# Biasing the accumulator-chain semaphores by one, and dropping the trivially true wait on the first mask unpack

A Trainium2 kernel in raw Bass, reviewed for correctness before it was run.

## The reference

~~~python
import numpy as np
import jax
import jax.numpy as jnp
def _softmax(x, axis=-1):
    return jax.nn.softmax(x, axis=axis)
def _gelu(x):
    return jax.nn.gelu(x, approximate=True)
def _silu(x):
    return jax.nn.silu(x)
def _sigmoid(x):
    return jax.nn.sigmoid(x)
def _layernorm(x, axis=-1, eps=1e-05):
    m = jnp.mean(x, axis=axis, keepdims=True)
    v = jnp.var(x, axis=axis, keepdims=True)
    return (x - m) / jnp.sqrt(v + eps)
def _scatter_add(tgt, idx, src, axis=0):
    return tgt.at[idx].add(src)
def _segment_sum(src, seg, n):
    return jax.ops.segment_sum(src, seg, n)
kernel_name = 'mk_adj_resnorm_d2_adj_r2_ba421a'
def setup_inputs(seed: int=0):
    np.random.seed(seed)
    _w = jnp.asarray
    def _rec_inputs():
        import jax
        import jax.numpy as jnp
        _gk = jax.random.key(seed)
        x = -0.0002928 + 1 * jax.random.normal(jax.random.fold_in(_gk, 1), (4096, 256), jnp.float32)
        _a = jax.random.bernoulli(jax.random.fold_in(_gk, 2), 0.00390625, (4096, 4096))
        _a = jnp.logical_or(_a, jnp.swapaxes(_a, -1, -2))
        _a = jnp.logical_or(_a, jnp.eye(4096, dtype=bool))
        _af = _a.astype(jnp.float32)
        adj = _af
        return (x, adj)
    x, adj = _rec_inputs()
    def _L0_gnn_setup():
        import jax, jax.numpy as jnp
        import numpy as np
        N = 4096
        F_IN = 256
        F_OUT = 256
        DENSITY = 0.01
        key = jax.random.key(seed)
        k_x, k_adj, k_w, k_b = jax.random.split(key, 4)
        input_features = jax.random.normal(k_x, (N, F_IN), dtype=jnp.float32)
        adj = (jax.random.uniform(k_adj, (N, N)) < DENSITY).astype(jnp.float32)
        idx = jnp.arange(N)
        adj = adj.at[idx, idx].set(1.0)
        W = jax.random.normal(k_w, (F_IN, F_OUT), dtype=jnp.float32) / np.sqrt(F_IN)
        b = jax.random.normal(k_b, (F_OUT,), dtype=jnp.float32) * 0.01
        return {'input_features': input_features, 'adj': adj, 'W': W, 'b': b}
    _L0_gnn_all = _L0_gnn_setup()
    _L0_gnn_in = {k: v for k, v in _L0_gnn_all.items() if k in ('W', 'b')}
    del _L0_gnn_all
    def _L1_gnn_setup():
        import jax, jax.numpy as jnp
        import numpy as np
        KAPPA = -1.0
        EPS = 1e-10
        N, D_IN, D_OUT = (4096, 256, 256)
        def _artan_k(x):
            sc = np.sqrt(-KAPPA)
            return jnp.arctanh(jnp.clip(sc * x, -1.0 + 1e-07, 1.0 - 1e-07)) / sc
        def _tan_k(x):
            sc = np.sqrt(-KAPPA)
            return jnp.tanh(sc * x) / sc
        def _clamp_abs(x, eps=EPS):
            return jnp.where(x >= 0, 1.0, -1.0) * jnp.maximum(jnp.abs(x), eps)
        def _norm(x):
            return jnp.sqrt(jnp.maximum(jnp.sum(x * x, axis=-1, keepdims=True), EPS * EPS))
        def mobius_matvec(W, x):
            x_norm = _norm(x)
            mx = x @ W
            mx_norm = _norm(mx)
            res = _tan_k(mx_norm / x_norm * _artan_k(x_norm)) * (mx / mx_norm)
            return jnp.where(mx_norm <= EPS, 0.0, res)
        def mobius_scalar_mul(r, x):
            x_norm = _norm(x)
            return _tan_k(r * _artan_k(x_norm)) * (x / x_norm)
        def weighted_midpoint_lincomb(A, X):
            gamma = jnp.maximum(2.0 / (1.0 + KAPPA * jnp.sum(X * X, axis=-1, keepdims=True)), 1e-15)
            denom = _clamp_abs(A @ (gamma - 1.0))
            nom = A @ (gamma * X)
            two_mean = nom / denom
            sq = jnp.sum(two_mean * two_mean, axis=-1, keepdims=True)
            a_mean = two_mean / (1.0 + jnp.sqrt(jnp.maximum(1.0 + KAPPA * sq, EPS)))
            alpha = jnp.sum(A, axis=-1, keepdims=True)
            return mobius_scalar_mul(alpha, a_mean)
        def logmap0(x):
            xn = _norm(x)
            return _artan_k(xn) * x / xn
        def expmap0(u):
            un = _norm(u)
            return _tan_k(un) * u / un
        key = jax.random.key(seed)
        k1, k2, k3 = jax.random.split(key, 3)
        X = jax.random.normal(k1, (N, D_IN), dtype=jnp.float32) * 0.001
        A_hat = jax.random.uniform(k2, (N, N), dtype=jnp.float32) / N
        W = jax.random.normal(k3, (D_IN, D_OUT), dtype=jnp.float32) * 0.01
        return {'X': X, 'A_hat': A_hat, 'W': W}
    _L1_gnn_all = _L1_gnn_setup()
    _L1_gnn_in = {k: v for k, v in _L1_gnn_all.items() if k in ('W',)}
    del _L1_gnn_all
    return {'x': x, 'adj': adj, 'L0_gnn_W': _L0_gnn_in['W'], 'L0_gnn_b': _L0_gnn_in['b'], 'L1_gnn_W': _L1_gnn_in['W']}
def reference(x, adj, L0_gnn_W, L0_gnn_b, L1_gnn_W):
    import jax
    import jax.numpy as jnp
    def _L0_gnn_ref(input_features, adj, W, b):
        import jax, jax.numpy as jnp
        import numpy as np
        N = 4096
        F_IN = 256
        F_OUT = 256
        DENSITY = 0.01
        A = (adj != 0).astype(input_features.dtype)
        hidden = input_features @ W + b
        deg = jnp.sum(A, axis=0)
        return A @ hidden / deg[:, None]
    def _L1_gnn_ref(X, A_hat, W):
        import jax, jax.numpy as jnp
        import numpy as np
        KAPPA = -1.0
        EPS = 1e-10
        N, D_IN, D_OUT = (4096, 256, 256)
        def _artan_k(x):
            sc = np.sqrt(-KAPPA)
            return jnp.arctanh(jnp.clip(sc * x, -1.0 + 1e-07, 1.0 - 1e-07)) / sc
        def _tan_k(x):
            sc = np.sqrt(-KAPPA)
            return jnp.tanh(sc * x) / sc
        def _clamp_abs(x, eps=EPS):
            return jnp.where(x >= 0, 1.0, -1.0) * jnp.maximum(jnp.abs(x), eps)
        def _norm(x):
            return jnp.sqrt(jnp.maximum(jnp.sum(x * x, axis=-1, keepdims=True), EPS * EPS))
        def mobius_matvec(W, x):
            x_norm = _norm(x)
            mx = x @ W
            mx_norm = _norm(mx)
            res = _tan_k(mx_norm / x_norm * _artan_k(x_norm)) * (mx / mx_norm)
            return jnp.where(mx_norm <= EPS, 0.0, res)
        def mobius_scalar_mul(r, x):
            x_norm = _norm(x)
            return _tan_k(r * _artan_k(x_norm)) * (x / x_norm)
        def weighted_midpoint_lincomb(A, X):
            gamma = jnp.maximum(2.0 / (1.0 + KAPPA * jnp.sum(X * X, axis=-1, keepdims=True)), 1e-15)
            denom = _clamp_abs(A @ (gamma - 1.0))
            nom = A @ (gamma * X)
            two_mean = nom / denom
            sq = jnp.sum(two_mean * two_mean, axis=-1, keepdims=True)
            a_mean = two_mean / (1.0 + jnp.sqrt(jnp.maximum(1.0 + KAPPA * sq, EPS)))
            alpha = jnp.sum(A, axis=-1, keepdims=True)
            return mobius_scalar_mul(alpha, a_mean)
        def logmap0(x):
            xn = _norm(x)
            return _artan_k(xn) * x / xn
        def expmap0(u):
            un = _norm(u)
            return _tan_k(un) * u / un
        XW = mobius_matvec(W, X)
        AXW = weighted_midpoint_lincomb(A_hat, XW)
        return expmap0(jax.nn.relu(logmap0(AXW)))
    x = _layernorm(x + _L0_gnn_ref(x, adj, L0_gnn_W, L0_gnn_b), axis=-1)
    x = _layernorm(x + _L1_gnn_ref(x, adj, L1_gnn_W), axis=-1)
    return x
_drawn_inputs = setup_inputs
def setup_inputs(seed=0):
    import zlib
    import numpy as np
    out = dict(_drawn_inputs(seed))
    spreads = {}
    factors = {'L0_gnn_b': 5.965}
    for name, (base, spread) in spreads.items():
        noise = np.random.default_rng([zlib.crc32(name.encode()), seed]).standard_normal(out[name].shape)
        drawn = base * np.exp(spread * noise) if base else spread * noise
        out[name] = jnp.asarray(drawn.astype(out[name].dtype))
    for name, factor in factors.items():
        out[name] = (out[name] * factor).astype(out[name].dtype)
    return out
~~~

## The kernel before

This version passed the check below.

~~~python
from contextlib import ExitStack
import concourse.bass as bass
from concourse import mybir
P = 128
N = 4096
F = 256
T = N // P
PAIRS = T // 2
KS = 8
CS = 4
KT = F // P
HALF = N // 2
BITS = 32
G = F + 2
F32 = mybir.dt.float32
F32R = mybir.dt.float32r
BF16 = mybir.dt.bfloat16
I32 = mybir.dt.int32
U8 = mybir.dt.uint8
U16 = mybir.dt.uint16
U32 = mybir.dt.uint32
ALU = mybir.AluOpType
ACT = mybir.ActivationFunctionType
LN_EPS = 1e-5
EPS = 1e-10
ATANH_MAX = 0.99999988079071044921875
SERIES_BELOW = 0.25
SERIES = [1.0 / (2 * n + 1) for n in range(9)]
def adj_resnorm(nc, x, adj, w0, bias, w1, out):
    x_rows = x.rearrange("(k w c) f -> w k (c f)", k=KS, c=CS)
    out_rows = out.rearrange("(k w c) f -> k w (c f)", k=KS, c=CS)
    adj_rows = adj.rearrange("(k w c) j -> k c w j", k=KS, c=CS)
    with ExitStack() as ctx:
        def sb(name, shape, dt):
            return ctx.enter_context(nc.sbuf_tensor(name, shape, dt))
        def psum(name, shape, dt):
            return ctx.enter_context(nc.psum_tensor(name, shape, dt))
        def sem(name):
            return ctx.enter_context(nc.semaphore(name))
        feats = sb("feats", [P, T, 2, G], F32R)
        bits = sb("bits", [P, 2, N], U16)
        nodes = sb("nodes", [P, T, F], F32)
        wide = sb("wide", [P, T * G], F32)
        mask = sb("mask", [P, 2, N], U8)
        colsum = sb("colsum", [P, N // 4], I32)
        planes = sb("planes", [P, BITS, 2 * P], U16)
        ones_zeros = sb("ones_zeros", [P, 2, BITS, P], F32R)
        fold4 = sb("fold4", [P, 512], I32)
        fold2 = sb("fold2", [P, 256], I32)
        packed = sb("packed", [P, 2, P], I32)
        w0_sb = sb("w0_sb", [P, KT, F], F32)
        w1_sb = sb("w1_sb", [P, KT, F], F32)
        bias_sb = sb("bias_sb", [P, F], F32)
        ident = sb("ident", [P, P], F32)
        ones_bf = sb("ones_bf", [P, 1], BF16)
        junk = sb("junk", [P, F], F32)
        stats = sb("stats", [P, 4, 6], F32)
        moments = sb("moments", [P, T, 2], F32)
        small = {n: sb(n, [P, T], F32) for n in (
            "half", "neg_half", "inv_deg", "var", "rstd", "x_ss", "mx_ss", "x_norm", "mx_norm",
            "v0", "v1", "v2", "v3", "arg", "fun", "atanh", "gamma1", "scale", "nom_ss", "inv_den",
            "coef", "u_ss")}
        pair_ss = sb("pair_ss", [P, 2], F32)
        group_moments = sb("group_moments", [P, CS, 2], F32)
        below = sb("below", [P, T], U32)
        scratch = planes[:, :, :].rearrange("p b i -> p (b i)")
        xT = scratch[:, 0:2 * 2 * F].bitcast(F32).rearrange("p (b f) -> p b f", b=2)
        hid = scratch[:, 4 * F:8 * F].bitcast(F32).rearrange("p (b f) -> p b f", b=2)
        x1_ring = scratch[:, 12 * F:16 * F].bitcast(F32).rearrange("p (b f) -> p b f", b=2)
        x_ring = nodes[:, 0:2 * CS, :]
        junk2 = scratch[:, 10 * F:12 * F].bitcast(F32)
        counts = scratch[:, 0:N].bitcast(BF16)
        chunks = wide[:, 0:4 * HALF].rearrange("p (q j) -> p q j", q=4)
        x_again = wide[:, 0:T * F].rearrange("p (t f) -> p t f", t=T)
        mx = x_again
        sums = wide[:, :].rearrange("p (t g) -> p t g", t=T)
        mask_words = mask[:, :, :].bitcast(I32)
        p_rows = psum("p_rows", [P, 2, 512], F32)
        p_dense = psum("p_dense", [P, 2, 512], F32)
        p_bits = psum("p_bits", [P, 512], F32)
        p_sums = psum("p_sums", [P, 2, 512], F32)
        p_deg = psum("p_deg", [P, 512], F32)
        w_landed = sem("w_landed")
        x_landed = [sem(f"x_landed{i}") for i in range(2)]
        xa_landed = sem("xa_landed")
        adj_landed = [sem(f"adj_landed{i}") for i in range(4)]
        const_ready = sem("const_ready")
        x_transposed = sem("x_transposed")
        xT_stored = sem("xT_stored")
        dense_done = sem("dense_done")
        dense_used = sem("dense_used")
        split_step = sem("split_step")
        chunk_masked = sem("chunk_masked")
        fold_step = sem("fold_step")
        packed_ready = sem("packed_ready")
        bytes_counted = sem("bytes_counted")
        bits_transposed = sem("bits_transposed")
        bits_stored = sem("bits_stored")
        unpacked = sem("unpacked")
        converted = sem("converted")
        product_done = sem("product_done")
        sums_stored = sem("sums_stored")
        counts_ready = sem("counts_ready")
        deg_done = sem("deg_done")
        wait_passed = sem("wait_passed")
        x1_ready = sem("x1_ready")
        mx_stored = sem("mx_stored")
        feats_ready = sem("feats_ready")
        ss_done = sem("ss_done")
        ss_kept = sem("ss_kept")
        nom_ss_done = sem("nom_ss_done")
        step = sem("step")
        loop_step = sem("loop_step")
        pow_arg = sem("pow_arg")
        pow_done = sem("pow_done")
        act_arg = sem("act_arg")
        act_done = sem("act_done")
        u_ready = sem("u_ready")
        u_ss_done = sem("u_ss_done")
        rows_out = sem("rows_out")
        out_stored = sem("out_stored")
        block = ctx.enter_context(nc.Block())
        @block.sync
        def _(sp):
            sp.dma_start(w0_sb[:, :, :], w0.rearrange("(k p) n -> p k n", p=P)).then_inc(w_landed, 16)
            sp.dma_start(bias_sb[:, :], bias.rearrange("(a n) -> a n", a=1).broadcast_to((P, F))).then_inc(w_landed, 16)
            sp.dma_start(w1_sb[:, :, :], w1.rearrange("(k p) n -> p k n", p=P)).then_inc(w_landed, 16)
            with sp.Fori(0, KS) as k:
                for c in range(CS):
                    for h in range(2):
                        q = 2 * (c % 2) + h
                        sp.wait_ge(chunk_masked, 2 * CS * k + 2 * c + h + 1)
                        sp.dma_start(chunks[:, q, :], adj_rows[bass.ds(k, 1), c, :, h * HALF:(h + 1) * HALF])\
                            .then_inc(adj_landed[q], 16)
            sp.wait_ge(chunk_masked, 4 + 2 * T)
            sp.dma_start(x_again.rearrange("p (k c) f -> p k (c f)", c=CS), x_rows).then_inc(xa_landed, 16)
            with sp.Fori(0, KS) as k:
                sp.wait_ge(rows_out, k + 1)
                sp.dma_start(out_rows[bass.ds(k, 1), :, :],
                             nodes[:, bass.ds(CS * k, CS), :].rearrange("p c f -> p (c f)")).then_inc(out_stored, 16)
            sp.wait_ge(out_stored, 16 * KS)
        @block.gpsimd
        def _(pool):
            pool.memset(ident[:, :], 0.0).then_inc(const_ready, 1)
            pool.wait_ge(const_ready, 1)
            pool.affine_select(out=ident[:, :], in_=ident[:, :], compare_op=ALU.not_equal, fill=1.0, base=0,
                               pattern=[[-1, P]], channel_multiplier=1).then_inc(const_ready, 1)
            pool.memset(ones_bf[:, :], 1.0).then_inc(const_ready, 1)
            pool.memset(small["half"][:, :], 0.5)
            pool.memset(small["neg_half"][:, :], -0.5)
            pool.memset(colsum[:, :], 0)
            pool.memset(feats[:, :, 0, F + 1:G].bitcast(F32), 1.0)
            pool.memset(feats[:, :, 1, F + 1:G].bitcast(F32), 0.0).then_inc(const_ready, 1)
            pool.wait_ge(const_ready, 4)
            pool.sem_inc(bytes_counted, 2)
            with pool.Fori(0, PAIRS) as v:
                for b in range(2):
                    pool.wait_ge(chunk_masked, 4 + 4 * v + 2 * b + 2)
                    pool.wait_ge(bytes_counted, 2 + 2 * v + b)
                    pool.tensor_tensor(colsum[:, :], colsum[:, :], mask_words[:, b, :], ALU.add)\
                        .then_inc(bytes_counted, 1)
            def power(n, dst, exponent):
                pool.wait_ge(pow_arg, n + 1)
                pool.tensor_tensor(dst[:, :], small["v0"][:, :], exponent[:, :], ALU.pow).then_inc(pow_done, 1)
            power(0, small["rstd"], small["neg_half"])
            power(1, small["x_norm"], small["half"])
            power(2, small["mx_norm"], small["half"])
            power(3, small["v1"], small["half"])
            power(4, small["v1"], small["half"])
            power(5, small["v1"], small["half"])
            power(6, small["v1"], small["half"])
            power(7, small["rstd"], small["neg_half"])
        @block.scalar
        def _(act):
            def load_x(k, par):
                act.dma_start(x_ring[:, par * CS:(par + 1) * CS, :].rearrange("p c f -> p (c f)"),
                              x_rows[:, bass.ds(k, 1), :]).then_inc(x_landed[par], 16)
            load_x(0, 0)
            load_x(1, 1)
            def store_xT(n, b):
                act.wait_ge(x_transposed, n + 1)
                act.wait_ge(dense_done, n + 1)
                act.activation(xT[:, b, :], p_rows[:, b, 0:F], ACT.Copy).then_inc(xT_stored, 1)
            def chunk(kk, last):
                for par in range(2):
                    for c in range(CS):
                        store_xT(8 * kk + 4 * par + c, c % 2)
                    if not last:
                        act.wait_ge(x_landed[par], 16 * (kk + 1))
                        load_x(2 * kk + 2 + par, par)
            with act.Fori(0, KS // 2 - 1) as kk:
                chunk(kk, False)
            chunk(KS // 2 - 1, True)
            def store_bits(v):
                act.wait_ge(bits_transposed, 2 + 2 * v + 2)
                act.activation(bits[:, :, bass.ds(2 * P * v, 2 * P)],
                               p_bits[:, 0:2 * P].bitcast(U16).rearrange("p (i h) -> p h i", h=2),
                               ACT.Copy).then_inc(bits_stored, 1)
            def convert(v, b):
                act.wait_ge(unpacked, v + 1)
                act.wait_ge(product_done, 2 * v + b + 1)
                act.activation(ones_zeros[:, b, :, :], planes[:, :, b * P:(b + 1) * P], ACT.Copy)\
                    .then_inc(converted, 1)
            def store_sums(n, dst, src):
                act.wait_ge(product_done, 2 + n + 1)
                act.activation(dst, src, ACT.Copy).then_inc(sums_stored, 1)
            def store0(s, b):
                store_sums(2 * s + b, nodes[:, bass.ds(2 * s + b, 1), :], p_sums[:, b, 0:F])
            def store1(s, b):
                act.wait_ge(product_done, 2 + T + 2 * s + b + 1)
                act.wait_ge(nom_ss_done, 2 * s + b)
                act.activation(junk[:, :], p_sums[:, b, 0:F], ACT.Square,
                               accum_out=small["nom_ss"][:, bass.ds(2 * s + b, 1)]).then_inc(nom_ss_done, 1)
                act.wait_ge(nom_ss_done, 2 * s + b + 1)
                store_sums(T + 2 * s + b, sums[:, bass.ds(2 * s + b, 1), :], p_sums[:, b, 0:G])
            store_bits(0)
            convert(0, 0)
            with act.Fori(0, PAIRS - 1) as s:
                convert(s, 1)
                store_bits(s + 1)
                convert(s + 1, 0)
                store0(s, 0)
                store0(s, 1)
            convert(PAIRS - 1, 1)
            store0(PAIRS - 1, 0)
            store0(PAIRS - 1, 1)
            act.wait_ge(counts_ready, 1)
            with act.Fori(0, PAIRS) as u:
                for b in range(2):
                    store_xT(T + 2 * u + b, b)
                    act.wait_ge(dense_done, 2 + T + 2 * u + b + 1)
                    act.activation(mx[:, bass.ds(2 * u + b, 1), :], p_dense[:, b, 0:F], ACT.Copy)\
                        .then_inc(mx_stored, 1)
                    act.activation(junk[:, :], p_dense[:, b, 0:F], ACT.Square,
                                   accum_out=small["mx_ss"][:, bass.ds(2 * u + b, 1)]).then_inc(mx_stored, 1)
                    act.wait_ge(mx_stored, 4 * u + 2 * b + 2)
                    act.sem_inc(dense_used, 1)
            def function(n, which):
                act.wait_ge(act_arg, n + 1)
                act.activation(small["fun"][:, :], small["arg"][:, :], which).then_inc(act_done, 1)
            function(0, ACT.Ln)
            function(1, ACT.Tanh)
            convert(PAIRS, 0)
            with act.Fori(0, PAIRS - 1) as s:
                convert(PAIRS + s, 1)
                convert(PAIRS + s + 1, 0)
                store1(s, 0)
                store1(s, 1)
            convert(2 * PAIRS - 1, 1)
            store1(PAIRS - 1, 0)
            store1(PAIRS - 1, 1)
            function(2, ACT.Ln)
            function(3, ACT.Tanh)
            function(4, ACT.Ln)
            with act.Fori(0, T) as t:
                act.wait_ge(u_ready, t + 1)
                act.wait_ge(u_ss_done, t)
                act.activation(junk[:, :], sums[:, bass.ds(t, 1), 0:F], ACT.Square,
                               accum_out=small["u_ss"][:, bass.ds(t, 1)]).then_inc(u_ss_done, 1)
            function(5, ACT.Tanh)
        @block.tensor
        def _(pe):
            pe.sem_inc(dense_done, 2)
            pe.sem_inc(bits_transposed, 2)
            pe.sem_inc(product_done, 2)
            pe.wait_ge(const_ready, 4)
            pe.wait_ge(w_landed, 48)
            def transpose_rows(rows, b):
                for k in range(KT):
                    last = pe.transpose(p_rows[:, b, k * P:(k + 1) * P], rows[:, k * P:(k + 1) * P], ident[:, :])
                last.then_inc(x_transposed, 1)
            def dense(n, b, w):
                pe.wait_ge(xT_stored, n + 1)
                pe.wait_ge(dense_used, n + 1)
                for k in range(KT):
                    last = pe.matmul(p_dense[:, b, 0:F], xT[:, b, k * P:(k + 1) * P], w[:, k, :],
                                     start=(k == 0), stop=(k == KT - 1))
                last.then_inc(dense_done, 1)
            with pe.Fori(0, KS // 2) as kk:
                for c in range(2 * CS):
                    n = 2 * CS * kk + c
                    if c % CS == 0:
                        pe.wait_ge(x_landed[c // CS], 16 * (kk + 1))
                    transpose_rows(x_ring[:, c, :], c % 2)
                    dense(n, c % 2, w0_sb)
            def transpose_bits(v):
                pe.wait_ge(packed_ready, 2 * v + 2)
                pe.wait_ge(bits_stored, v + 1)
                for b in range(2):
                    pe.transpose(p_bits[:, b * P:(b + 1) * P], packed[:, b, :].bitcast(F32), ident[:, :])\
                        .then_inc(bits_transposed, 1)
            def product(n, b, width):
                pe.wait_ge(converted, n + 1)
                pe.wait_ge(sums_stored, n + 1)
                for plane in range(BITS):
                    t = CS * (plane % 8) + plane // 8
                    for part in range(2):
                        last = pe.matmul(p_sums[:, b, 0:width], ones_zeros[:, b, plane, :],
                                         feats[:, t, part, 0:width],
                                         start=(plane == 0 and part == 0),
                                         stop=(plane == BITS - 1 and part == 1))
                last.then_inc(product_done, 1)
            transpose_bits(0)
            pe.wait_ge(split_step, 3 * T)
            with pe.Fori(0, PAIRS - 1) as s:
                transpose_bits(s + 1)
                for b in range(2):
                    product(2 * s + b, b, F)
            for b in range(2):
                product(2 * (PAIRS - 1) + b, b, F)
            pe.wait_ge(counts_ready, 1)
            by_tile = counts.rearrange("p (k w c) -> p k w c", k=KS, c=CS)
            for k in range(KS):
                for c in range(CS):
                    last = pe.matmul(p_deg[:, CS * k + c:CS * k + c + 1], by_tile[:, k, :, c], ones_bf[:, :],
                                     start=True, stop=True)
            last.then_inc(deg_done, 1)
            with pe.Fori(0, PAIRS) as u:
                for b in range(2):
                    pe.wait_ge(x1_ready, 2 * u + b + 1)
                    transpose_rows(x1_ring[:, b, :], b)
                    dense(T + 2 * u + b, b, w1_sb)
            pe.wait_ge(feats_ready, T)
            with pe.Fori(0, PAIRS) as s:
                for b in range(2):
                    product(T + 2 * s + b, b, G)
        @block.vector
        def _(dve):
            dve.sem_inc(chunk_masked, 4)
            dve.sem_inc(dense_used, 2)
            dve.sem_inc(bits_stored, 1)
            dve.sem_inc(sums_stored, 2)
            dve.wait_ge(w_landed, 48)
            with dve.Fori(0, PAIRS) as u:
                for b in range(2):
                    n = 2 * u + b
                    hi = feats[:, bass.ds(n, 1), 0, 0:F]
                    lo = feats[:, bass.ds(n, 1), 1, 0:F]
                    dve.wait_ge(dense_done, 2 + n + 1)
                    dve.tensor_tensor(hid[:, b, :], p_dense[:, b, 0:F], bias_sb[:, :], ALU.add)\
                        .then_inc(split_step, 1)
                    dve.wait_ge(split_step, 3 * n + 1)
                    dve.sem_inc(dense_used, 1)
                    dve.tensor_copy(hi, hid[:, b, :]).then_inc(split_step, 1)
                    dve.wait_ge(split_step, 3 * n + 2)
                    dve.tensor_tensor(lo, hid[:, b, :], hi.bitcast(F32), ALU.subtract).then_inc(split_step, 1)
            def pack(v, b):
                n = 2 * v + b
                dve.wait_ge(bytes_counted, n + 1)
                for h in range(2):
                    dve.wait_ge(adj_landed[2 * b + h], 16 * (v + 1))
                    dve.tensor_scalar(mask[:, b, h * HALF:(h + 1) * HALF], chunks[:, 2 * b + h, :], 0.0, None,
                                      ALU.not_equal).then_inc(chunk_masked, 1)
                words = mask_words[:, b, :]
                dve.wait_ge(chunk_masked, 4 + 2 * n + 2)
                dve.scalar_tensor_tensor(out=fold4[:, :], in0=words[:, 512:1024], scalar=4, in1=words[:, 0:512],
                                         op0=ALU.logical_shift_left, op1=ALU.bitwise_or).then_inc(fold_step, 1)
                dve.wait_ge(fold_step, 2 * n + 1)
                dve.scalar_tensor_tensor(out=fold2[:, :], in0=fold4[:, 256:512], scalar=2, in1=fold4[:, 0:256],
                                         op0=ALU.logical_shift_left, op1=ALU.bitwise_or).then_inc(fold_step, 1)
                dve.wait_ge(fold_step, 2 * n + 2)
                dve.wait_ge(bits_transposed, n + 1)
                dve.scalar_tensor_tensor(out=packed[:, b, :], in0=fold2[:, 128:256], scalar=1, in1=fold2[:, 0:128],
                                         op0=ALU.logical_shift_left, op1=ALU.bitwise_or).then_inc(packed_ready, 1)
            def unpack(v, rows):
                dve.wait_ge(bits_stored, 1 + v + 1)
                unpack_rows(v, rows)
            def unpack_rows(v, rows):
                dve.wait_ge(converted, 2 * v)
                for h in range(2):
                    for s in range(16):
                        last = dve.tensor_scalar(planes[:, 16 * h + s, :], bits[:, h, rows], s, 1,
                                                 ALU.logical_shift_right, ALU.bitwise_and)
                last.then_inc(unpacked, 1)
            dve.wait_ge(dense_done, 2 + T)
            dve.wait_ge(split_step, 3 * T)
            pack(0, 0)
            pack(0, 1)
            unpack(0, bass.ds(0, 2 * P))
            pack(1, 0)
            pack(1, 1)
            with dve.Fori(0, PAIRS - 2) as s:
                pack(s + 2, 0)
                unpack(s + 1, bass.ds(2 * P * (s + 1), 2 * P))
                pack(s + 2, 1)
            unpack(PAIRS - 1, bass.ds(2 * P * (PAIRS - 1), 2 * P))
            dve.wait_ge(converted, 2 * PAIRS)
            dve.wait_ge(bytes_counted, 2 + T)
            dve.tensor_copy(counts, colsum[:, :].bitcast(U8)).then_inc(counts_ready, 1)
            made = [0]
            def link(ins):
                made[0] += 1
                ins.then_inc(step, 1)
                dve.wait_ge(step, made[0])
            def sm(n):
                return small[n][:, :]
            def ts(dst, a, s1, s2, op0, op1=None):
                if op1 is None:
                    link(dve.tensor_scalar(sm(dst), sm(a), s1, None, op0))
                else:
                    link(dve.tensor_scalar(sm(dst), sm(a), s1, s2, op0, op1))
            def tt(dst, a, b, op=ALU.mult):
                link(dve.tensor_tensor(sm(dst), sm(a), sm(b), op))
            def recip(dst, a):
                link(dve.reciprocal(sm(dst), sm(a)))
            asked = {"pow": 0, "act": 0}
            def power():
                dve.sem_inc(pow_arg, 1)
                asked["pow"] += 1
                dve.wait_ge(pow_done, asked["pow"])
            def function():
                dve.sem_inc(act_arg, 1)
                asked["act"] += 1
                dve.wait_ge(act_done, asked["act"])
            def atanh_of(a):
                ts("v1", a, ATANH_MAX, None, ALU.min)
                ts("v2", "v1", -1.0, 1.0, ALU.mult, ALU.add)
                recip("v2", "v2")
                ts("v3", "v1", 1.0, None, ALU.add)
                tt("arg", "v3", "v2")
                function()
                ts("atanh", "fun", 0.5, None, ALU.mult)
                tt("v2", "v1", "v1")
                ts("v3", "v2", SERIES[-1], SERIES[-2], ALU.mult, ALU.add)
                for c in SERIES[-3::-1]:
                    tt("v3", "v3", "v2")
                    ts("v3", "v3", c, None, ALU.add)
                tt("v3", "v3", "v1")
                link(dve.tensor_scalar(below[:, :], sm("v1"), SERIES_BELOW, None, ALU.is_lt))
                link(dve.copy_predicated(sm("atanh"), below[:, :], sm("v3")))
            dve.wait_ge(deg_done, 1)
            link(dve.reciprocal(sm("inv_deg"), p_deg[:, 0:T]))
            dve.wait_ge(xa_landed, 16)
            dve.wait_ge(sums_stored, 2 + T)
            def layer_stats(base, residual):
                with dve.Fori(0, KS) as k:
                    for c in range(CS):
                        last = residual(CS * k + c)
                    last.then_inc(loop_step, 1)
                    dve.wait_ge(loop_step, base + 4 * k + 1)
                    dve.sem_inc(wait_passed, 1)
                    for c in range(CS):
                        last = dve.bn_stats(stats[:, c, :], nodes[:, bass.ds(CS * k + c, 1), :].rearrange("p a f -> p (a f)"))
                    last.then_inc(loop_step, 1)
                    dve.wait_ge(loop_step, base + 4 * k + 2)
                    dve.sem_inc(wait_passed, 1)
                    for c in range(CS):
                        last = dve.bn_aggr(group_moments[:, c, :], stats[:, c, :])
                    last.then_inc(loop_step, 1)
                    dve.wait_ge(loop_step, base + 4 * k + 3)
                    dve.sem_inc(wait_passed, 1)
                    dve.tensor_copy(moments[:, bass.ds(CS * k, CS), :], group_moments[:, :, :]).then_inc(loop_step, 1)
                dve.wait_ge(loop_step, base + 4 * KS)
                link(dve.tensor_scalar(sm("v0"), moments[:, :, 1], LN_EPS, None, ALU.add))
                power()
            def row(t):
                return nodes[:, bass.ds(t, 1), :].rearrange("p a f -> p (a f)")
            def normalized(t, dst=None):
                return dve.tensor_scalar(row(t) if dst is None else dst, row(t), moments[:, bass.ds(t, 1), 0], small["rstd"][:, bass.ds(t, 1)],
                                         ALU.subtract, ALU.mult)
            layer_stats(0, lambda t: dve.scalar_tensor_tensor(
                out=row(t), in0=row(t), scalar=small["inv_deg"][:, bass.ds(t, 1)],
                in1=x_again[:, bass.ds(t, 1), :].rearrange("p a f -> p (a f)"), op0=ALU.mult, op1=ALU.add))
            with dve.Fori(0, PAIRS) as u:
                for b in range(2):
                    t = 2 * u + b
                    dve.wait_ge(x_transposed, T + t - 1)
                    normalized(t, x1_ring[:, b, :]).then_inc(x1_ready, 1)
                    normalized(t)
                    dve.wait_ge(x1_ready, t + 1)
                    dve.wait_ge(ss_done, t)
                    dve.tensor_tensor_reduce(out=junk2, in0=x1_ring[:, b, :], in1=x1_ring[:, b, :], scale=1.0,
                                             scalar=0.0, op0=ALU.mult, op1=ALU.add,
                                             accum_out=pair_ss[:, b:b + 1]).then_inc(ss_done, 1)
                dve.wait_ge(ss_done, 2 * u + 2)
                dve.sem_inc(wait_passed, 1)
                dve.tensor_copy(small["x_ss"][:, bass.ds(2 * u, 2)], pair_ss[:, :]).then_inc(ss_kept, 1)
            dve.wait_ge(ss_kept, PAIRS)
            dve.wait_ge(mx_stored, 2 * T)
            link(dve.tensor_scalar(sm("v0"), sm("x_ss"), EPS * EPS, None, ALU.max))
            power()
            ts("v0", "mx_ss", EPS * EPS, None, ALU.max)
            power()
            atanh_of("x_norm")
            recip("v1", "x_norm")
            tt("v2", "mx_norm", "v1")
            tt("arg", "v2", "atanh")
            function()
            recip("v1", "mx_norm")
            tt("v1", "fun", "v1")
            ts("v2", "mx_norm", EPS, None, ALU.is_gt)
            tt("v1", "v1", "v2")
            tt("v2", "v1", "v1")
            tt("v2", "v2", "mx_ss")
            ts("v2", "v2", -1.0, 1.0, ALU.mult, ALU.add)
            recip("v2", "v2")
            ts("v2", "v2", 2.0, 1e-15, ALU.mult, ALU.max)
            ts("gamma1", "v2", 1.0, None, ALU.subtract)
            tt("scale", "v1", "v2")
            link(dve.tensor_copy(feats[:, :, 0, F], sm("gamma1")))
            link(dve.tensor_tensor(feats[:, :, 1, F], sm("gamma1"), feats[:, :, 0, F].bitcast(F32), ALU.subtract))
            with dve.Fori(0, T) as t:
                rows = mx[:, bass.ds(t, 1), :]
                hi = feats[:, bass.ds(t, 1), 0, 0:F]
                lo = feats[:, bass.ds(t, 1), 1, 0:F]
                scale = small["scale"][:, bass.ds(t, 1)]
                dve.tensor_scalar(hi, rows, scale, None, ALU.mult).then_inc(split_step, 1)
                dve.wait_ge(split_step, 3 * T + t + 1)
                dve.scalar_tensor_tensor(out=lo, in0=rows, scalar=scale, in1=hi.bitcast(F32), op0=ALU.mult,
                                         op1=ALU.subtract).then_inc(feats_ready, 1)
            with dve.Fori(0, PAIRS) as s:
                unpack_rows(PAIRS + s, bass.ds(2 * P * s, 2 * P))
            dve.wait_ge(sums_stored, 2 + 2 * T)
            dve.wait_ge(nom_ss_done, T)
            den = sums[:, :, F]
            alpha = sums[:, :, F + 1]
            link(dve.tensor_scalar(sm("v0"), den, 0.0, None, ALU.is_ge))
            ts("v0", "v0", 2.0, -1.0, ALU.mult, ALU.add)
            link(dve.scalar_tensor_tensor(out=sm("v1"), in0=den, scalar=-1.0, in1=den, op0=ALU.mult, op1=ALU.max))
            ts("v1", "v1", EPS, None, ALU.max)
            tt("v1", "v1", "v0")
            recip("inv_den", "v1")
            tt("v2", "inv_den", "inv_den")
            tt("v2", "v2", "nom_ss")
            ts("v2", "v2", -1.0, 1.0, ALU.mult, ALU.add)
            ts("v0", "v2", EPS, None, ALU.max)
            power()
            ts("v1", "v1", 1.0, None, ALU.add)
            recip("v1", "v1")
            tt("coef", "inv_den", "v1")
            tt("v2", "coef", "coef")
            tt("v2", "v2", "nom_ss")
            ts("v0", "v2", EPS * EPS, None, ALU.max)
            power()
            link(dve.tensor_copy(sm("x_norm"), sm("v1")))
            atanh_of("x_norm")
            link(dve.tensor_tensor(sm("arg"), sm("atanh"), alpha, ALU.mult))
            function()
            recip("v1", "x_norm")
            tt("v1", "v1", "fun")
            tt("coef", "coef", "v1")
            tt("v2", "coef", "coef")
            tt("v2", "v2", "nom_ss")
            ts("v0", "v2", EPS * EPS, None, ALU.max)
            power()
            link(dve.tensor_copy(sm("x_norm"), sm("v1")))
            atanh_of("x_norm")
            recip("v1", "x_norm")
            tt("v1", "v1", "atanh")
            tt("coef", "coef", "v1")
            with dve.Fori(0, T) as t:
                nom = sums[:, bass.ds(t, 1), 0:F]
                dve.tensor_scalar(nom, nom, small["coef"][:, bass.ds(t, 1)], 0.0, ALU.mult, ALU.max)\
                    .then_inc(u_ready, 1)
            dve.wait_ge(u_ss_done, T)
            ts("v0", "u_ss", EPS * EPS, None, ALU.max)
            power()
            link(dve.tensor_copy(sm("arg"), sm("v1")))
            recip("v2", "arg")
            function()
            tt("coef", "fun", "v2")
            layer_stats(4 * KS, lambda t: dve.scalar_tensor_tensor(
                out=row(t), in0=sums[:, bass.ds(t, 1), 0:F].rearrange("p a f -> p (a f)"),
                scalar=small["coef"][:, bass.ds(t, 1)], in1=row(t), op0=ALU.mult, op1=ALU.add))
            with dve.Fori(0, KS) as k:
                for c in range(CS):
                    last = normalized(CS * k + c)
                last.then_inc(rows_out, 1)
_INS = ["x", "adj", "L0_gnn_W", "L0_gnn_b", "L1_gnn_W"]
def kernel(**inputs):
    import numpy as _np
    import concourse.bacc as _bacc
    from concourse import mybir as _mybir
    from concourse.bass_utils import run_bass_kernel_spmd as _run
    nc = _bacc.Bacc("TRN2", target_bir_lowering=False, num_devices=1, dynamic_dma_scratch_size=512)
    arrays, args = {}, []
    for name in _INS:
        a = _np.ascontiguousarray(inputs[name])
        arrays[f"in_{name}_dram"] = a
        args.append(nc.dram_tensor(f"in_{name}_dram", a.shape, _mybir.dt.from_np(a.dtype), kind="ExternalInput").ap())
    args.append(nc.dram_tensor("out_0_dram", (N, F), F32, kind="ExternalOutput").ap())
    adj_resnorm(nc, *args)
    r = _run(nc, [arrays], core_ids=[0])
    return r.results[0]["out_0_dram"]
~~~

## The change

The change removes waits for a semaphore value of zero from the kernel. `nom_ss_done`, `u_ss_done` and `ss_done` each get one increment when their owning engine starts, and every wait on them is raised by one, so the first trip of each loop waits for 1 instead of 0. For the first mask unpack, whose `converted` target would be zero, the wait is left out when the kernel is built. Data flow, buffers and arithmetic stay as they were.

~~~diff
--- before.py
+++ after.py
@@ -174,8 +174,10 @@
         def _(act):
             def load_x(k, par):
                 act.dma_start(x_ring[:, par * CS:(par + 1) * CS, :].rearrange("p c f -> p (c f)"),
                               x_rows[:, bass.ds(k, 1), :]).then_inc(x_landed[par], 16)
+            act.sem_inc(nom_ss_done, 1)
+            act.sem_inc(u_ss_done, 1)
             load_x(0, 0)
             load_x(1, 1)
             def store_xT(n, b):
                 act.wait_ge(x_transposed, n + 1)
@@ -207,12 +209,12 @@
             def store0(s, b):
                 store_sums(2 * s + b, nodes[:, bass.ds(2 * s + b, 1), :], p_sums[:, b, 0:F])
             def store1(s, b):
                 act.wait_ge(product_done, 2 + T + 2 * s + b + 1)
-                act.wait_ge(nom_ss_done, 2 * s + b)
+                act.wait_ge(nom_ss_done, 2 * s + b + 1)
                 act.activation(junk[:, :], p_sums[:, b, 0:F], ACT.Square,
                                accum_out=small["nom_ss"][:, bass.ds(2 * s + b, 1)]).then_inc(nom_ss_done, 1)
-                act.wait_ge(nom_ss_done, 2 * s + b + 1)
+                act.wait_ge(nom_ss_done, 2 * s + b + 2)
                 store_sums(T + 2 * s + b, sums[:, bass.ds(2 * s + b, 1), :], p_sums[:, b, 0:G])
             store_bits(0)
             convert(0, 0)
             with act.Fori(0, PAIRS - 1) as s:
@@ -253,9 +255,9 @@
             function(3, ACT.Tanh)
             function(4, ACT.Ln)
             with act.Fori(0, T) as t:
                 act.wait_ge(u_ready, t + 1)
-                act.wait_ge(u_ss_done, t)
+                act.wait_ge(u_ss_done, t + 1)
                 act.activation(junk[:, :], sums[:, bass.ds(t, 1), 0:F], ACT.Square,
                                accum_out=small["u_ss"][:, bass.ds(t, 1)]).then_inc(u_ss_done, 1)
             function(5, ACT.Tanh)
         @block.tensor
@@ -325,8 +327,9 @@
                 for b in range(2):
                     product(T + 2 * s + b, b, G)
         @block.vector
         def _(dve):
+            dve.sem_inc(ss_done, 1)
             dve.sem_inc(chunk_masked, 4)
             dve.sem_inc(dense_used, 2)
             dve.sem_inc(bits_stored, 1)
             dve.sem_inc(sums_stored, 2)
@@ -365,9 +368,10 @@
             def unpack(v, rows):
                 dve.wait_ge(bits_stored, 1 + v + 1)
                 unpack_rows(v, rows)
             def unpack_rows(v, rows):
-                dve.wait_ge(converted, 2 * v)
+                if not isinstance(v, int) or v > 0:
+                    dve.wait_ge(converted, 2 * v)
                 for h in range(2):
                     for s in range(16):
                         last = dve.tensor_scalar(planes[:, 16 * h + s, :], bits[:, h, rows], s, 1,
                                                  ALU.logical_shift_right, ALU.bitwise_and)
@@ -467,13 +471,13 @@
                     dve.wait_ge(x_transposed, T + t - 1)
                     normalized(t, x1_ring[:, b, :]).then_inc(x1_ready, 1)
                     normalized(t)
                     dve.wait_ge(x1_ready, t + 1)
-                    dve.wait_ge(ss_done, t)
+                    dve.wait_ge(ss_done, t + 1)
                     dve.tensor_tensor_reduce(out=junk2, in0=x1_ring[:, b, :], in1=x1_ring[:, b, :], scale=1.0,
                                              scalar=0.0, op0=ALU.mult, op1=ALU.add,
                                              accum_out=pair_ss[:, b:b + 1]).then_inc(ss_done, 1)
-                dve.wait_ge(ss_done, 2 * u + 2)
+                dve.wait_ge(ss_done, 2 * u + 3)
                 dve.sem_inc(wait_passed, 1)
                 dve.tensor_copy(small["x_ss"][:, bass.ds(2 * u, 2)], pair_ss[:, :]).then_inc(ss_kept, 1)
             dve.wait_ge(ss_kept, PAIRS)
             dve.wait_ge(mx_stored, 2 * T)
@@ -510,9 +514,9 @@
                                          op1=ALU.subtract).then_inc(feats_ready, 1)
             with dve.Fori(0, PAIRS) as s:
                 unpack_rows(PAIRS + s, bass.ds(2 * P * s, 2 * P))
             dve.wait_ge(sums_stored, 2 + 2 * T)
-            dve.wait_ge(nom_ss_done, T)
+            dve.wait_ge(nom_ss_done, 1 + T)
             den = sums[:, :, F]
             alpha = sums[:, :, F + 1]
             link(dve.tensor_scalar(sm("v0"), den, 0.0, None, ALU.is_ge))
             ts("v0", "v0", 2.0, -1.0, ALU.mult, ALU.add)
@@ -551,9 +555,9 @@
             with dve.Fori(0, T) as t:
                 nom = sums[:, bass.ds(t, 1), 0:F]
                 dve.tensor_scalar(nom, nom, small["coef"][:, bass.ds(t, 1)], 0.0, ALU.mult, ALU.max)\
                     .then_inc(u_ready, 1)
-            dve.wait_ge(u_ss_done, T)
+            dve.wait_ge(u_ss_done, 1 + T)
             ts("v0", "u_ss", EPS * EPS, None, ALU.max)
             power()
             link(dve.tensor_copy(sm("arg"), sm("v1")))
             recip("v2", "arg")
~~~

## The check

The check is the build for the chip, then a run in the instruction-level simulator with its race detector on. The run must end, and the outputs must be finite and agree with the reference within bounds. The ways it can end:

A. it passes
B. a data race: two accesses to the same memory (SBUF, PSUM or DRAM) that nothing orders, a PSUM bank conflict among them
C. a semaphore race: a wait that different increments can meet, or an increment or clear that is not ordered with a wait and can change what the wait sees
D. deadlock or hang: instructions wait on each other for ever, whether the build finds the cycle, the simulator stops, or the run times out
E. NaN or inf turns up in an output or on the way
F. wrong values: finite, but they differ from the reference by more than the check allows
G. a read of memory that was never written or still holds another tile's data, or an access out of bounds
H. the build refuses the kernel: no space, an operand or instruction that the hardware rules do not allow, or a check of the builder such as low-precision accumulation
I. the chip stops the program with an error

## The review, before the run

The edit touches four semaphores and no operand. The main risk is therefore a wait whose target was not shifted along with its semaphore, or a wait whose removal takes away an ordering that was in use.

**`nom_ss_done`.** The increments are `act.sem_inc(nom_ss_done, 1)` plus one per `store1` activation: 1 + 2·16 = 33.
- Before tile n = 2s+b there have been 1+n, and the wait is `2 * s + b + 1`. At n=0 it needs 1, which the seed supplies. At n=31 it needs 32, which is the seed plus 31 squares.
- After the square the wait is `2 * s + b + 2`, so it needs this tile's own increment. The WAW on `junk` stays ordered.
- The peeled call `store1(PAIRS - 1, b)` passes an int and follows the same formula.
- The vector engine waits for `1 + T` = 33, the exact total. Left at 32, it could have read `nom_ss` before the last column was written.

**`u_ss_done`.** One seed plus 32 squares gives 33. The loop waits for `t + 1`, which after t squares is exactly the count. The consumer waits for `1 + T` = 33.

**`ss_done`.** The seed is `dve.sem_inc(ss_done, 1)`. At tile t = 2u+b the wait is `t + 1`, with 1+t increments made. After both tiles the count is 1+2u+2, and the wait is `2 * u + 3`. `pair_ss` is still read only after both reductions. No other line waits on this semaphore.

**Semaphore races.** Each of the three is incremented by one engine only. The seed comes first in that engine's stream, long before the first wait. Every later wait equals the exact number of increments made so far, so no subset of later increments can meet it early. Mixing a sequencer increment with engine completions on one semaphore is already done by `chunk_masked` and `bytes_counted` in the version that passed.

**Deadlock.** Each seed stands unconditionally at the head of its own engine's program, with no wait in front. Each first-trip wait of 1 is therefore met locally.

**The dropped `converted` wait.** The guard is `if not isinstance(v, int) or v > 0`.
- Calls are `unpack(0, …)`, `s + 1` in a hardware loop, the int `PAIRS - 1` = 15, and `PAIRS + s`. Only the first skips the wait, and its target was 0, which ordered nothing.
- `unpack(0)` writes `planes`, which aliases `xT` and `hid`. It is still protected by `dve.wait_ge(dense_done, 2 + T)` and `dve.wait_ge(split_step, 3 * T)`.
- Its read of `bits` is still behind `dve.wait_ge(bits_stored, 1 + v + 1)`, that is 2: one seed and the first `store_bits`.
- That wait now directly precedes 32 `tensor_scalar` instructions. If it is attached to the first, the other 31 follow in the vector queue, which the Trainium skill's PSUM page describes as strict FIFO. Later unpacks already rely on this for `converted`.
- The next unpack waits for `converted` ≥ 2, so `planes` is not overwritten under `convert(0, 0)` or `convert(0, 1)`.

**Buffers and banks.** `p_sums`, `p_rows`, `p_dense` and `p_bits` keep their waits on `product_done`, `sums_stored`, `x_transposed`, `dense_done` and `bits_stored`. `store1` still finishes its square before the copy that releases the bank.

**Build.** The new wait targets are the same kind of loop expression as before, with perhaps one more distinct value per loop. `sem_inc` is already used on both engines. No shape, dtype, address or numeric expression changes and every raised wait matches its count, so uninitialised reads and accuracy are as in the passing version.

The place that deserves the least trust is the `ss_done` chain. It carries two different targets in one loop body and guards `pair_ss`, `junk2` and the copy into `x_ss`. With u=0 the targets are 1, 2, 3; with u=1 they are 3, 4, 5. All match the counts.

A 0.94, B 0.015, C 0.02, D 0.01, E 0.002, F 0.005, G 0.002, H 0.005, I 0.001

Forecast: A.

## The result

The version passed the check.

## Which parts matter

Each of these was run through the same check:

- the change without its part at lines 211 to 257 (from `act.wait_ge(nom_ss_done, 2 * s + b)`) of the kernel before: failed with a data race ("RaceCondition: Single-core race (core 0) / WRITE(junk) without proper synchronization with prior op WRITE(junk) which is Activation instruction #222, but this WRITE is only synchronized with Activation instructions through #220. / Prior Instruction I-484 : ACT Activation out=[dt.float32@junk_set:[[256, 128], [1, 256]], dt.float32@nom_ss_set:R[Activation_tmp_482][[32, 128], [1, 1]]] in=[dt.float32@p_sums_set:[[1024, 128], [1, 256]], 0, 1, 0] func=ActivationFunctionType.Square  update:S[nom_ss_done]++1")
- the change without its part at lines 369 to 471 (from `dve.wait_ge(converted, 2 * v)`) of the kernel before: passed the check
- the change without its part at lines 514 to 555 (from `dve.wait_ge(nom_ss_done, T)`) of the kernel before: read memory that it had not written, or went out of bounds ("RuntimeError: Attempt to read data for sbuf tensor u_ss (id: 46) accessed memory that's partially uninitialized")

## Why

The change adds one increment ahead of three chains and raises every wait on them by one. It holds because each raised target again equals the exact number of increments due at that point.

**The scalar engine's chains.** `nom_ss_done` has its seed plus one increment per square in `store1`. Before tile n = 2s+b the count due is 1+n, and the wait is `2 * s + b + 1`. The wait after the square, `2 * s + b + 2`, needs that tile's own increment. `u_ss_done` works the same way with `t + 1`.

These waits order successive writes of the shared `junk`. With the three scalar waits left at their old targets and the seeds kept, the detector reported a race on `junk`. By count, the target for n = 1 would be 1, which the seed alone meets. The square of tile 1 could then start with the square of tile 0 unordered. The reported prior instruction is a `Square` that writes `junk` and `nom_ss`, so it comes from `store1`. The `u_ss_done` wait was reverted in the same run, and its own effect was not seen.

**The vector engine's readers.** `dve.wait_ge(u_ss_done, 1 + T)` needs 33, which is the seed and all 32 squares. With the old target T, the seed and 31 squares are enough, and the last column of `u_ss` can be read before it is written. The run without this part stopped with `u_ss` "partially uninitialized".

That run also put `nom_ss_done` back to T, but it did not stop at `nom_ss`. The code accounts for this. The line before it is `dve.wait_ge(sums_stored, 2 + 2 * T)`, and the last copy counted there is issued only after `act.wait_ge(nom_ss_done, 2 * s + b + 2)`. The vector wait on `nom_ss_done` is therefore covered. Reverting it alone was not run.

**`ss_done`.** Two waits stand in the loop. The part from the `converted` line to line 471 takes in `dve.wait_ge(ss_done, t)`, but not the later wait at line 475, which stayed at `2 * u + 3`. Without that part the check still passed.

- For b = 0 the previous trip's pair wait already covers every earlier reduction.
- For b = 1 the old target 2u+1 no longer covers reduction 2u, which shares `junk2`. However, `dve.wait_ge(x1_ready, t + 1)` needs the normalization of tile 2u+1, and that is issued after reduction 2u on the same engine. The detector's wording, "synchronized with Activation instructions through #220", fits a rule that counts an engine's completions in order. That is the likely cover, though the run does not print it.

The pair wait is what orders `pair_ss` before the copy into `x_ss`. At `2 * u + 2` the seed, the earlier reductions and the pair's first one would meet it. That slip was not run.

**The dropped wait.** Only `unpack(0, …)` skips `converted`, where the target was 0 and ordered nothing. The same passing run kept that wait, so the guard is not needed for this check.

**Not settled.** No run removes a seed. By count, a missing `u_ss_done` seed would leave the wait for 1 at t = 0 unmet, with only the square behind it able to raise the value. The version before passed with its waits for zero, so nothing shown makes the rewrite necessary here.

## On a chip

The Trainium skill's PSUM page says a sequencer increment can fire before earlier engine work completes; by the code this is harmless here, because each seed stands before any work that its chain counts. For the shared `junk2`, the raised `ss_done` wait asks directly for the earlier reduction's completion, so it does not depend on the in-order reading suggested above. Nothing shown settles the chip's timing or its results.

## The review in hindsight

The forecast was right, and counting each chain's seed and increments against every target decided it. The counts for the `nom_ss_done` waits in `store1` and for the reader's `u_ss_done` at 33 are the ones the failing runs bear out.

One statement was wrong. On the vector wait for `nom_ss_done` the review said: "Left at 32, it could have read `nom_ss` before the last column was written." It judged that wait alone. The preceding `dve.wait_ge(sums_stored, 2 + 2 * T)`, together with the scalar wait before the last copy, already orders that column. The sentence belonged to `u_ss_done`, whose reader has no such second cover, and there the review only gave the total.

The review also named `ss_done` as least trustworthy without noticing that `dve.wait_ge(x1_ready, t + 1)` probably covers its first wait. The run with that wait left at `t` passed. The pair wait `2 * u + 3` remains a fair place to look, since no run shown reverts it.

## What to carry to other kernels

When a semaphore gets a starting increment, raise every wait on it, in the producing engine as well as in the reader. A wait left one too low can be met with one operation still unfinished; here that gave a race on a shared scratch buffer in one run and a read of a partly unwritten `u_ss` in another. Before calling a low wait fatal, look for a second wait on the same path that already covers the access: a run with one wait left low still passed, probably through such a cover. That cover leans on one engine's completions being counted in order, which nothing shown settles for the chip, so it is no reason to leave the wait low.
